# A change to a kernel

A Trainium2 kernel in raw Bass. Each change is traced through the code before it is run; then its result is given, and at the end why.

## The inputs

From the reference program:

~~~python
kernel_name = 'mk_gnn_preln_d2_gnn_r8_20d13c'
~~~

The reference program's inputs, by name, type and shape:

~~~text
x: float32 [1250, 512]
src: int32 [20000]
dst: int32 [20000]
L0_gnn_norm1_g: float32 [512]
L0_gnn_norm1_b: float32 [512]
L0_gnn_norm2_g: float32 [512]
L0_gnn_norm2_b: float32 [512]
L0_gnn_W_conv: float32 [512, 512]
L0_gnn_b_conv: float32 [512]
L0_gnn_Wq: float32 [512, 512]
L0_gnn_Wk: float32 [512, 512]
L0_gnn_Wv: float32 [512, 512]
L0_gnn_Wo: float32 [512, 512]
L0_gnn_proj: float32 [256, 64]
L1_gnn_eps: float32 []
L1_gnn_W1: float32 [512, 1024]
L1_gnn_b1: float32 [1024]
L1_gnn_g1: float32 [1024]
L1_gnn_be1: float32 [1024]
L1_gnn_W2: float32 [1024, 512]
L1_gnn_b2: float32 [512]
L1_gnn_g2: float32 [512]
L1_gnn_be2: float32 [512]
~~~

## The kernel

This version passes the check below. Parts that the changes do not touch are left out, as marked.

~~~python
from contextlib import ExitStack
import concourse.bass as bass
from concourse import mybir
F32 = mybir.dt.float32
F32R = mybir.dt.float32r
F16 = mybir.dt.float16
F8 = mybir.dt.float8e4
I32 = mybir.dt.int32
U8 = mybir.dt.uint8
ALU = mybir.AluOpType
ACT = mybir.ActivationFunctionType
AX = mybir.AxisListType
P = 128
KIB = 1024
N, D, HID, E = 1250, 512, 1024, 20000
HEADS, DH, M, MAXN = 8, 64, 256, 256
LN_EPS = BN_EPS = 1e-5
KEPS = 1e-6
T = 10
L = N // T
FB = D // P
HB = HID // P
CH = 125
NCH = E // CH
G = 8
Q = 4
W = 50
NW = N // W
HW = W // 2
NH = 2 * NW
HALF = T * HW
CODES = 2 * HALF
BIG = 16
CHUNK_ORDER = (0, 2, 1, 3, 5, 4, 6, 7)
FIRST_HALF, SECOND_HALF = 5, 2
CHUNK_COLS = [(0 if j < FIRST_HALF else HALF, CODES if j >= SECOND_HALF else HALF) for j in range(G)]
COLS = [(0, 450), (450, 400), (850, 400)]
NC = len(COLS)
Y_TILES = [(0, 1), (1, 2), (2, 4), (4, 6), (6, 8), (8, 10)]
Y_PIECES = [(a * L, b * L) for a, b in Y_TILES]
Y_OF = [next(j for j, (a, b) in enumerate(Y_TILES) if a <= i < b) for i in range(T)]
WIN_SHIFT, WIN_MUL = 17, 5243
TILE_SHIFT, TILE_MUL = 17, 1049
assert all(d * WIN_MUL >> WIN_SHIFT == d // HW and d * TILE_MUL >> TILE_SHIFT == d // L for d in range(N))
assert NCH == 160 and L * T == N and W * NW == N and CODES <= 512 and BIG * CH <= 2048
PARAMS = [("n1g", FB), ("n1b", FB), ("n2g", FB), ("n2b", FB), ("bc", FB),
          ("b1", HB), ("g1", HB), ("be1", HB), ("b2", FB), ("g2", FB), ("be2", FB)]
NPAR = sum(n for _, n in PARAMS)
# ... lines 49 to 51 left out
SLOTS = [s.split() for s in (
# ... lines 53 to 56 left out
SQ_AT, SPLIT_AT, H_AT = 2, 6, 6
LONE_FROM = 8
COUNT_BANK = [t % 2 if t < LONE_FROM else 0 for t in range(NW)]
COUNT_PREV = [max((u for u in range(t) if COUNT_BANK[u] == COUNT_BANK[t]), default=None) for t in range(NW)]
LAST_IN_1 = max(t for t in range(NW) if COUNT_BANK[t])
assert len(SLOTS) == NW + 1
LAST = "A31 D2 A02 A12 A22 A32".split()
A1_FIRST = [(f, c) for f in (0, 1) for c in range(NC)]
A1_REST = [(f, c) for c in range(NC) for f in (2, 3)]
PAIR_BANKS = {f"UK{g}": (2, 3) for g in range(4)} | {f"{u}{g}": (4, 5) for g in range(4) for u in ("UQ", "QT")}
LONE_BANKS = {name: bank for bank, names in enumerate((
# ... lines 68 to 71 left out
LAST_BANKS = (6, 0, 1, 2, 3, 7)
assert len(LAST_BANKS) == len(LAST)
def plan_banks():
    place, used = {}, [0] * 8
    def take(name, bank):
        place[name] = (bank, used[bank])
        used[bank] += 1
    take("codes", 2)
    take("ranges", 3)
    for slot in SLOTS:
        for name in slot:
            if name in PAIR_BANKS:
                for bank in PAIR_BANKS[name]:
                    take(f"{name}.{bank % 2}", bank)
            elif name in LONE_BANKS:
                take(name, LONE_BANKS[name])
    for name, bank in zip(LAST, LAST_BANKS):
        take(name, bank)
    for n, (f, c) in enumerate(A1_FIRST):
        take(f"B{f}{c}", n)
    take("x0", 6)
    take("x1", 7)
    for i in range(T):
        if i >= 2:
            take(f"x{i}", 6)
        take(f"g{i}", 7)
    for n, (f, c) in enumerate(A1_REST):
        take(f"B{f}{c}", n)
    n = 6
    for b in range(HB):
        for c in range(NC):
            take(f"Z{b}{c}", n % 8)
            n += 1
    n = 0
    for f in range(FB):
        for c in range(NC):
            take(f"U{f}{c}", n % 6)
            n += 1
        for j in range(3):
            take(f"out{f}{j}", 6 + (3 * f + j) % 2)
    take("spare", 0)
    return place
PLACE = plan_banks()
W1_AT = (3, 7)
RAW = [name for slot in SLOTS for name in slot if name[0] == "A"]
OUT_TILES = [(0, 4), (4, 8), (8, 10)]
class Own:
    def __init__(self, eng, sem):
        self.eng, self.sem, self.n = eng, sem, 0
    def mark(self, ins):
        self.n += 1
        ins.then_inc(self.sem, 1)
        return self.n
    def after(self, n):
        self.eng.wait_ge(self.sem, n)
    def step(self, ins):
        self.after(self.mark(ins))
def gnn_kernel(nc, x, src, dst, params, eps, w_conv, wq, wk, wv, wo, proj, w1, w2, out):
    with ExitStack() as ctx:
        sems = {}
        def sem(name):
            if name not in sems:
                sems[name] = ctx.enter_context(nc.semaphore(name))
            return sems[name]
        def place(name, shape, dt, kib):
            pad = nc.sbuf_tensor(name + "_at", [P, int(kib * KIB)], U8)
            pad.__enter__()
            it = nc.sbuf_tensor(name, shape, dt)
            t = it.__enter__()
            it.__exit__(None, None, None)
            pad.__exit__(None, None, None)
            return t
# ... lines 144 to 176 left out
        mv_f = place("mv_f", [P, HB, 2], F32, 86.84375)
        mv_row = place("mv_row", [L, T, 2], F32, 86.90625)
        bn_tmp = place("bn_tmp", [P, 2, HB], F32, 87)
        bn_s = place("bn_s", [P, HB], F32, 87.09375)
        bn_t = place("bn_t", [P, HB], F32, 87.125)
# ... lines 182 to 192 left out
        AT = place("AT", [L, T, N], F16, 8)
# ... lines 194 to 199 left out
        S = place("S", [CH, 2, P, G], F16, 128.5)
# ... lines 201 to 208 left out
        HR = T
        hring = place("hring", [L, HR, D], F32, 182.25)
        x_in = [place(f"x_in{n}", [L, 2, D], F32, at) for n, at in enumerate((45, 49, 53, 57, 61))]
        def x_tile(i):
            return x_in[i // 2][:, i % 2, :]
# ... lines 214 to 239 left out
        x1 = place("x1", [L, T, D], F32, 154)
# ... lines 241 to 251 left out
        ur = place("ur", [P, 2, N], F32, 138)
        orr = place("orr", [P, 2, N], F32, 174)
        banks = [ctx.enter_context(nc.psum_tensor(f"bank{i}", [P, 512], F32)) for i in range(8)]
        full = [sem(f"full{i}") for i in range(8)]
        free = [sem(f"free{i}") for i in range(8)]
        def open_group(eng, name):
            bank, turn = PLACE[name]
            if turn:
                eng.wait_ge(free[bank], turn)
            return banks[bank]
        def close_group(ins, name):
            ins.then_inc(full[PLACE[name][0]], 1)
        def read_group(eng, name):
            bank, turn = PLACE[name]
            eng.wait_ge(full[bank], turn + 1)
            return banks[bank]
        def free_group(ins, name):
            ins.then_inc(free[PLACE[name][0]], 1)
        def counts_of(t):
            return banks[COUNT_BANK[t]][0:L, 0:CODES].rearrange("p (h a b) -> p h a b", h=2, a=T)
        def at_of(A, t):
            return A[:, :, t * W:(t + 1) * W].rearrange("p a (h b) -> p h a b", h=2)
        def heads_of(name):
            g = int(name[2])
            return 2 * g, 2 * g + 1
        def pcol(name, k=0, n=1):
            return par[:, PAR0[name] + k:PAR0[name] + k + n]
        x_t = x.rearrange("(t l) d -> t l d", l=L)
        out_t = out.rearrange("(t l) d -> l t d", l=L)
        dst_t, src_t = (a.rearrange("(c e) -> c e", e=CH) for a in (dst, src))
        def w_t(w):
            return w.rearrange("(k p) n -> p k n", p=P)
        ROWS = (slice(0, 112), slice(112, L))
        def load_x(eng, pair):
            i = 2 * pair
            for r in ROWS:
                eng.dma_start(x_in[pair][r], x_t[i:i + 2].rearrange("t l d -> l t d")[r])\
                   .then_inc(sem(f"d_x{pair}"), 16)
        NCONST = 16
        block = ctx.enter_context(nc.Block())
        @block.sync
        def _(sp):
            for a, d in enumerate((dst_t, src_t)):
                sp.dma_start(edge[:, a, 0, :], d[0:P, :]).then_inc(sem("d_edge"), 16)
            sp.wait_ge(sem("s_epad"), 1)
            for a, d in enumerate((dst_t, src_t)):
                sp.dma_start(edge[0:NCH - P, a, 1, :], d[P:NCH, :]).then_inc(sem("d_edge"), 16)
            load_x(sp, 0)
            load_x(sp, 1)
            sp.dma_start(wB[:], w_t(wk)).then_inc(sem("d_wB"), 16)
            load_x(sp, 2)
            sp.dma_start(wA[:], w_t(wq)).then_inc(sem("d_wA"), 16)
            load_x(sp, 3)
            load_x(sp, 4)
            sp.dma_start(wC[:], w_t(w_conv)).then_inc(sem("d_wC"), 16)
            sp.wait_ge(full[PLACE["K1"][0]], PLACE["K1"][1] + 1)
            sp.dma_start(wB[:], w_t(wv)).then_inc(sem("d_wB"), 16)
            sp.wait_ge(full[PLACE["Q1"][0]], PLACE["Q1"][1] + 1)
            sp.dma_start(wA[:], w_t(wo)).then_inc(sem("d_wA"), 16)
            sp.wait_ge(full[PLACE["WO1"][0]], PLACE["WO1"][1] + 1)
            for half in range(2):
                for r in ROWS:
                    sp.dma_start(x1[r, 5 * half:5 * half + 5, :], x_t[5 * half:5 * half + 5].rearrange("t l d -> l t d")[r])\
                      .then_inc(sem(f"d_x1{half}"), 16)
            sp.dma_start(w1_s[:], w_t(w1)[:, 0:2, :]).then_inc(sem("d_w1"), 16)
            sp.wait_ge(sem("s_w1"), 1)
            sp.dma_start(w1_s[:], w_t(w1)[:, 2:4, :]).then_inc(sem("d_w1"), 16)
            sp.wait_ge(sem("s_w1"), 2)
            for f in range(FB):
                if f == 1:
                    sp.wait_ge(sem("s_x1h"), T)
                    sp.wait_ge(sem("s_hlb"), T)
                    sp.wait_ge(full[PLACE["g9"][0]], PLACE["g9"][1] + 1)
                if f == 2:
                    sp.wait_ge(full[PLACE["Z72"][0]], PLACE["Z72"][1] + 1)
                sp.dma_start(w2_s[f][:], w_t(w2)[:, :, f * P:(f + 1) * P]).then_inc(sem(f"d_w2{f}"), 16)
            for f in range(FB):
                for j, (t0, t1) in enumerate(OUT_TILES):
                    sp.wait_ge(sem("s_out"), 3 * f + j + 1)
                    for r in ROWS:
                        sp.dma_start(out_t[r, t0:t1, f * P:(f + 1) * P], x1[r, t0:t1, f * P:(f + 1) * P])\
                          .then_inc(sem("d_out"), 16)
            sp.wait_ge(sem("d_out"), 16 * FB * len(OUT_TILES) * len(ROWS))
        @block.gpsimd
        def _(pool):
            own = Own(pool, sem("own_pool"))
            pool.memset(edge[:, :, 1, :], 0).then_inc(sem("s_epad"), 1)
            c = sem("s_const")
            own.step(pool.memset(ident[:], 0.0))
            pool.affine_select(out=ident[:], in_=ident[:], compare_op=ALU.not_equal, fill=1.0, base=0,
                               pattern=[[-1, P]], channel_multiplier=1).then_inc(c, 1)
            pool.iota(win_of_lane[:], [[0, 1]], base=0, channel_multiplier=1,
# ... lines 344 to 367 left out
            pool.memset(ATlo_all[:].bitcast(I32), 0).then_inc(sem("s_atlo0"), 1)
            def row_scales(i, n, done):
                s, b = ln_s[:, i:i + n], ln_b[:, i:i + n]
                own.step(pool.tensor_tensor(s, ln_tmp[:, 0, i:i + n], minus_half[0:L, 0:n], ALU.pow))
                pool.tensor_tensor(b, ln_tmp[:, 1, i:i + n], s, ALU.mult).then_inc(done, 1)
            def inverse_root(k, done):
                pool.tensor_tensor(bn_tmp[:, 1, k:k + 1], var_eps[:, k:k + 1], minus_half[:, 0:1], ALU.pow).then_inc(done, 1)
            def batch_scales(k, n, g, b, done):
                s, t = bn_s[:, k:k + n], bn_t[:, k:k + n]
                own.step(pool.tensor_tensor(bn_tmp[:, 1, k:k + n], var_eps[:, k:k + n], minus_half[:, 0:n], ALU.pow))
                own.step(pool.tensor_tensor(s, bn_tmp[:, 1, k:k + n], g, ALU.mult))
                own.step(pool.tensor_tensor(bn_tmp[:, 0, k:k + n], mv_f[:, k:k + n, 0], s, ALU.mult))
                pool.tensor_tensor(t, b, bn_tmp[:, 0, k:k + n], ALU.subtract).then_inc(done, 1)
            for pair in range(T // 2):
                pool.wait_ge(sem("s_mv"), pair + 1)
# ... lines 383 to 393 left out
            def add_rows(i):
                pool.wait_ge(sem("s_hb"), i + 1)
                pool.wait_ge(sem("s_hhb"), i + 1)
                pool.tensor_tensor(x1[:, i, :], x1[:, i, :], hring1[:, i % 3, :], ALU.add).then_inc(sem("s_x1h"), 1)
            for i in range(T):
                pool.wait_ge(sem("s_mvb"), i + 1)
# ... lines 400 to 405 left out
            def low_agg1(order):
                nonlocal n
                for f, ci in order:
                    c0, w = COLS[ci]
                    pool.wait_ge(sem("s_agh1"), n + 1)
                    pool.tensor_tensor(agg_lo[:, f, c0:c0 + w], aggf[:, n % 4, 0:w],
                                       agg_hi[:, f, c0:c0 + w].bitcast(F32), ALU.subtract)\
                        .then_inc(sem("s_agl1"), 1)
                    n += 1
            low_agg1(A1_FIRST)
            low_agg1(A1_REST)
            def low_z(b):
                pool.wait_ge(sem("s_ah"), b + 1)
                pool.tensor_tensor(a_lo[:, b, :], zr[:, b % 2, :], a_hi[:, b, :].bitcast(F32), ALU.subtract)\
                    .then_inc(sem("s_al"), 1)
# ... lines 421 to 427 left out
                batch_scales(f, 1, pcol("g2", f), pcol("be2", f), sem("s_bnu"))
            pool.wait_ge(sem("s_mvu"), FB)
            inverse_root(FB - 1, sem("s_rootu"))
        @block.scalar
        def _(act):
            act.wait_ge(sem("s_const"), NCONST)
            act.activation(neg_id[:], ident[:], ACT.Copy, scale=-1.0).then_inc(sem("s_negid"), 1)
            act.dma_start(par_r[:], params).then_inc(sem("d_par"), 16)
            for a in range(2):
                act.dma_start(proj_d[:, :, a * DH:(a + 1) * DH], proj.rearrange("(a p) d -> p a d", p=P))\
                   .then_inc(sem("d_par"), 16)
            act.dma_start(eps_col[:], eps.broadcast_to([P, 1])).then_inc(sem("d_par"), 16)
            def copy(o, i, scale=1.0):
                return act.activation(o, i, ACT.Copy, scale=scale)
            def rows_T(i):
                ps = read_group(act, f"hT{i}")
                free_group(copy(hT[:, :, i * L:(i + 1) * L],
                                ps[:, 0:FB * L].rearrange("p (f l) -> p f l", f=FB)), f"hT{i}")
            def rows(i):
                act.wait_ge(sem(f"d_x{i // 2}"), 32)
                act.wait_ge(sem("s_rs"), i // 2 + 1)
                act.activation(hring[:, i % HR, :], x_tile(i), ACT.Relu,
                               bias=ln_b[:, i:i + 1], scale=ln_s[:, i:i + 1]).then_inc(sem("s_h"), 1)
            SCALE = float(DH) ** -0.25
            def attention(name):
# ... lines 453 to 520 left out
            def normed(i):
                act.wait_ge(sem("s_bn1"), 1)
                if i >= 2:
                    act.wait_ge(sem("s_hns"), i - 1)
                act.wait_ge(free[PLACE[f"hT{i}"][0]], PLACE[f"hT{i}"][1] + 1)
                for f in range(FB):
                    ins = act.activation(hn[:, i % 2, f, :], hT[:, f, i * L:(i + 1) * L], ACT.Identity,
                                         bias=bn_t[:, f:f + 1], scale=bn_s[:, f:f + 1])
                ins.then_inc(sem("s_hn"), 1)
            def conv_weights():
                act.wait_ge(sem("d_wC"), 16)
                act.activation(sqr[:], wC[:], ACT.Square, accum_out=ssq[:]).then_inc(sem("s_ssq"), 1)
            def conv_weights_high():
                act.wait_ge(sem("s_wscale"), 1)
                act.activation(wC_hi[:], wC[:], ACT.Identity, scale=wscale[:, 0:1]).then_inc(sem("s_wch"), 1)
            def conv_high(i):
                ps = read_group(act, f"G{i}")
                copy(hh[:, i, :], ps[0:L, :]).then_inc(sem("s_gh"), 1)
            def conv_low(i):
                act.wait_ge(sem("s_res"), i + 1)
                free_group(copy(hl[:, i, :], banks[PLACE[f"G{i}"][0]][0:L, :]), f"G{i}")
# ... lines 542 to 550 left out
            def counts_out(name):
                c = int(name[-1])
                c0, w = COLS[c]
                ps = read_group(act, name)
                if name[0] == "D":
                    free_group(copy(rdb[:, c0:c0 + w], ps[:, 0:w]), name)
                else:
                    n = RAW.index(name)
                    if n >= 2:
                        act.wait_ge(sem("s_raw"), n - 1)
                    free_group(copy(raw[:, n % 2, 0:w], ps[:, 0:w]), name)
            def late(name):
                return name[:2] in ("UQ", "MX")
# ... lines 564 to 603 left out
            def rows_T1(i):
                ps = read_group(act, f"g{i}")
                free_group(copy(hT[:, :, i * L:(i + 1) * L],
                                ps[:, 0:FB * L].rearrange("p (f l) -> p f l", f=FB)), f"g{i}")
            for i in range(T):
# ... lines 609 to 613 left out
                act.activation(hring1[:, i % 3, :], x1[:, i, :], ACT.Relu,
                               bias=ln_b[:, i:i + 1], scale=ln_s[:, i:i + 1]).then_inc(sem("s_hb"), 1)
                act.activation(hh[:, i, :], x1[:, i, :], ACT.Relu,
                               bias=ln_b[:, i:i + 1], scale=ln_s[:, i:i + 1]).then_inc(sem("s_hhb"), 1)
                if i:
                    rows_T1(i - 1)
# ... lines 620 to 625 left out
            def high_agg1(order):
                nonlocal n
                for f, ci in order:
                    c0, w = COLS[ci]
                    act.wait_ge(sem("s_agf1"), n + 1)
                    copy(agg_hi[:, f, c0:c0 + w], aggf[:, n % 4, 0:w]).then_inc(sem("s_agh1"), 1)
                    n += 1
            high_agg1(A1_FIRST)
            high_agg1(A1_REST)
            def z_out(b, ci):
                c0, w = COLS[ci]
                if ci == 0 and b >= 2:
                    act.wait_ge(sem("s_al"), b - 1)
                ps = read_group(act, f"Z{b}{ci}")
                ins = act.activation(zr[:, b % 2, c0:c0 + w], ps[:, 0:w], ACT.Identity, bias=pcol("b1", b))
                free_group(ins, f"Z{b}{ci}")
            def z_norm(b):
                act.wait_ge(sem("s_bnz"), b + 1)
                for c0, w in [(0, N)] if b < HB - 1 else COLS:
                    z = zr[:, b % 2, c0:c0 + w]
                    act.activation(z, z, ACT.Relu, bias=bn_t[:, b:b + 1], scale=bn_s[:, b:b + 1])\
                       .then_inc(sem("s_a"), 1)
            def w2_high(f):
                act.wait_ge(sem(f"d_w2{f}"), 16)
                if f == 1:
                    act.wait_ge(full[PLACE["Z72"][0]], PLACE["Z72"][1] + 1)
                copy(w2_hi[f][:], w2_s[f][:]).then_inc(sem("s_w2h"), 1)
# ... lines 653 to 656 left out
                z_out(b, 1)
                z_out(b, 2)
                if b == 1:
                    w2_high(0)
            z_norm(HB - 1)
            w2_high(1)
            def u_out(f, ci):
                c0, w = COLS[ci]
                ps = read_group(act, f"U{f}{ci}")
                ins = act.activation(ur[:, f % 2, c0:c0 + w], ps[:, 0:w], ACT.Identity, bias=pcol("b2", f))
                free_group(ins, f"U{f}{ci}")
            def u_norm(f):
                act.wait_ge(sem("s_bnu"), f + 1)
                if f >= 2:
                    act.wait_ge(full[PLACE[f"out{f - 2}2"][0]], PLACE[f"out{f - 2}2"][1] + 1)
                for j, (t0, t1) in enumerate(OUT_TILES):
                    if f == FB - 1 and j == 1:
                        continue
                    act.activation(orr[:, f % 2, t0 * L:t1 * L], ur[:, f % 2, t0 * L:t1 * L], ACT.Relu,
                                   bias=bn_t[:, f:f + 1], scale=bn_s[:, f:f + 1]).then_inc(sem(f"s_o{j}"), 1)
            for f in range(FB):
                u_out(f, 0)
                if f:
                    u_norm(f - 1)
                u_out(f, 1)
                u_out(f, 2)
                if f == 0:
                    w2_high(2)
                    w2_high(3)
            u_norm(FB - 1)
        @block.vector
        def _(dve):
            own = Own(dve, sem("own_dve"))
            dve.wait_ge(sem("d_edge"), 64)
            own.mark(dve.tensor_scalar(quo[:, 0], edge[:, 0], float(WIN_MUL), None, ALU.mult))
            own.step(dve.tensor_scalar(quo[:, 1], edge[:, 1], float(TILE_MUL), None, ALU.mult))
            own.mark(dve.tensor_scalar(quo[:, 0], quo[:, 0], WIN_SHIFT, None, ALU.logical_shift_right))
            own.step(dve.tensor_scalar(quo[:, 1], quo[:, 1], TILE_SHIFT, None, ALU.logical_shift_right))
            own.mark(dve.scalar_tensor_tensor(code_r[:, 0], quo[:, 0], float(HALF - HW), edge[:, 0], ALU.mult, ALU.add))
            own.mark(dve.scalar_tensor_tensor(code_r[:, 2], quo[:, 1], float(-L), edge[:, 1], ALU.mult, ALU.add))
# ... lines 697 to 700 left out
            def row_terms(i):
                dve.tensor_scalar(ln_tmp[:, 0, i:i + 1], mv_row[:, i, 1:2], LN_EPS, None, ALU.add)
                return dve.tensor_scalar(ln_tmp[:, 1, i:i + 1], mv_row[:, i, 0:1], -1.0, None, ALU.mult)
            def row_stats(i):
                dve.wait_ge(sem(f"d_x{i // 2}"), 32)
                own.step(dve.bn_stats(st_row[:, i % 2, :], x_tile(i)))
                own.step(dve.bn_aggr(mv_row[:, i, :], st_row[:, i % 2, :]))
                ins = row_terms(i)
                if i % 2:
                    ins.then_inc(sem("s_mv"), 1)
# ... lines 711 to 721 left out
            free_group(ins, "ranges")
            dve.wait_ge(free[PLACE["ranges"][0]], PLACE["ranges"][1] + 1)
            own.step(dve.tensor_tensor(sel[:, 0, :], sel[:, 1, :], chunk_down[:], ALU.mult))
            own.step(dve.tensor_tensor(sel[:, 1, :], sel[:, 1, :], chunk_up[:], ALU.mult))
# ... lines 726 to 733 left out
            def window_rows():
                ps = read_group(dve, "RG")
                own.step(dve.tensor_copy(win_p[:], ps[0:NW, 0:4]))
                dve.sem_inc(free[PLACE["RG"][0]], 1)
                lo0, hi0, lo1, hi1 = (win_p[:, k:k + 1] for k in range(4))
                own.mark(dve.scalar_tensor_tensor(win_f[:, 0:1], hi1, float(FIRST_HALF - G), hi0, ALU.add, ALU.max))
                own.mark(dve.scalar_tensor_tensor(win_f[:, 1:2], lo0, float(SECOND_HALF), lo1, ALU.add, ALU.subtract))
                own.step(dve.tensor_scalar(win[:, 0:1], lo0, 0.0, None, ALU.add))
                own.step(dve.scalar_tensor_tensor(win_f[:, 2:3], win_f[:, 0:1], float(-FIRST_HALF), lo0, ALU.add, ALU.subtract))
                own.step(dve.scalar_tensor_tensor(win[:, 1:2], win_f[:, 2:3], 0.0, win_f[:, 1:2], ALU.max, ALU.max))
                dve.sem_inc(sem("s_ranges"), 1)
            def lanes(slot, c):
                a = slo[:, bass.ds(c, G)].unsqueeze(1).broadcast_to([CH, P, G])
                dve.tensor_tensor(S[:, slot], iota_lane[0:CH], a, ALU.is_equal)
            def one_hot(slot, t, c, j, a, b):
                return dve.tensor_scalar(ring[:, slot, j, a:b], iota_code[0:CH, a:b], code[:, bass.ds(c + j, 1)],
                                         float(-CODES * t), ALU.subtract, ALU.is_equal)
            dve.wait_ge(free[PLACE["codes"][0]], PLACE["codes"][1] + 1)
            n_raw = [0]
            def attention(name):
                if name == "P":
                    ps = read_group(dve, name)
                    own.mark(dve.tensor_reduce(most[:], ps[0:1, 32:32 + NH], AX.X, ALU.max))
                    free_group(dve.tensor_copy(diag[:], ps[:, 0:32].rearrange("p (a n h) -> p a h n", a=2, n=2)), name)
                    dve.wait_ge(free[PLACE[name][0]], PLACE[name][1] + 1)
                elif name[:2] == "UK":
                    for j, h in enumerate(heads_of(name)):
# ... lines 761 to 764 left out
                elif name[:2] == "MX":
# ... lines 766 to 770 left out
                    dve.scalar_tensor_tensor(nbk[:, 2 * g:2 * g + 2, :], diag[:, 1, 2 * g:2 * g + 2, :], -1.0,
                                             kmaxall[:, 2 * g:2 * g + 2].unsqueeze(2).broadcast_to([P, 2, 2]),
                                             ALU.mult, ALU.subtract).then_inc(sem("s_nbk"), 1)
                elif name[:2] == "UQ":
                    for j, h in enumerate(heads_of(name)):
                        ps = read_group(dve, f"{name}.{j}")
                        own.step(dve.tensor_reduce(qmax[:, h, :], ps[:].rearrange("p (n m) -> p n m", n=2), AX.X, ALU.max))
                        dve.scalar_tensor_tensor(nbq[:, h, :], diag[:, 0, h, :], -1.0, qmax[:, h, :],
                                                 ALU.mult, ALU.subtract).then_inc(sem("s_nbq"), 1)
                elif name[0] == "O":
                    g = int(name[1])
# ... lines 782 to 790 left out
                elif name[0] == "D":
# ... lines 792 to 796 left out
                    else:
                        dve.wait_ge(free[PLACE[name][0]], PLACE[name][1] + 1)
                        ps = d
                    own.step(dve.tensor_scalar(d, ps, 1.0, wscale[:, 0:1], ALU.max, ALU.mult))
# ... lines 801 to 814 left out
            n_deg = [0]
            def feature_stats(f, ci, ap):
                return dve.bn_stats(st_f[:, f, ci, :], ap)
            def tile_stats(i):
                dve.wait_ge(free[PLACE[f"hT{i}"][0]], PLACE[f"hT{i}"][1] + 1)
                for f in range(FB):
                    own.mark(dve.bn_stats(st_1[:, f, i, :], hT[:, f, i * L:(i + 1) * L]))
            def normed_parts(i):
                dve.wait_ge(sem("s_hn"), i + 1)
                if i == 0:
                    dve.wait_ge(sem("s_wcl"), 1)
                if i >= 2:
                    dve.wait_ge(full[PLACE[f"G{i - 2}"][0]], PLACE[f"G{i - 2}"][1] + 1)
                own.step(dve.tensor_copy(hn_hi[:, i % 2], hn[:, i % 2]))
                dve.tensor_tensor(hn_lo[:, i % 2], hn[:, i % 2], hn_hi[:, i % 2], ALU.subtract).then_inc(sem("s_hns"), 1)
            def feature_moments(f):
                return dve.bn_aggr(mv_f[:, f, :], st_f[:, f].rearrange("p c s -> p (c s)"))
            def feature_terms(f, n):
                return dve.tensor_scalar(var_eps[:, f:f + n], mv_f[:, f:f + n, 1], BN_EPS, None, ALU.add)
# ... lines 834 to 843 left out
            def low_counts(t):
                if t == 0:
                    dve.wait_ge(sem("s_atlo0"), 1)
                with dve.If_lt(big_r, span_r):
                    dve.wait_ge(sem("s_at"), t + 1)
                    dve.tensor_tensor(at_of(ATlo, t), counts_of(t), at_of(AT, t), ALU.subtract, saturate=False)\
                       .then_inc(sem(f"s_lo{t % 2}"), 1)
                with dve.Else():
                    dve.wait_ge(sem("s_win"), t + 1)
                    dve.sem_inc(sem(f"s_lo{t % 2}"), 1)
            def load_range(t):
                dve.load([lo_r[t % 2], out_r[t % 2]], win[t:t + 1, :])
            def first_lanes(t):
                if t >= 2:
                    dve.wait_ge(sem("s_win"), t - 1)
                lanes(t % 2, dve.snap(lo_r[t % 2], min_val=0, max_val=NCH - 1))
            def first_chunks(t):
                lo = dve.snap(lo_r[t % 2], min_val=0, max_val=NCH - 1)
                for n, j in enumerate(CHUNK_ORDER):
                    ins = one_hot(t % 2, t, lo, j, *CHUNK_COLS[j])
                    if n % Q == Q - 1:
                        ins.then_inc(sem("s_hot"), 1)
                dve.reg_add(made, made, 1)
# ... lines 867 to 881 left out
            def mean_rows(name):
# ... lines 883 to 889 left out
                if name in RAW:
                    dve.wait_ge(free[PLACE[name][0]], PLACE[name][1] + 1)
                    dve.tensor_tensor(tmp, raw[:, RAW.index(name) % 2, 0:w], rdb[:, c0:c0 + w], ALU.mult)\
                       .then_inc(sem("s_raw"), 1)
                    dve.wait_ge(sem("s_raw"), RAW.index(name) + 1)
                else:
                    ps = read_group(dve, name)
                    free_group(dve.tensor_tensor(tmp, ps[:, 0:w], rdb[:, c0:c0 + w], ALU.mult), name)
                    dve.wait_ge(free[PLACE[name][0]], PLACE[name][1] + 1)
                own.mark(dve.scalar_tensor_tensor(hT[:, f, c0:c0 + w], tmp, neg_bc[:, f:f + 1], hT[:, f, c0:c0 + w],
                                                  ALU.max, ALU.add))
# ... lines 901 to 909 left out
            def piece(name):
                if name[0] == "A":
                    mean_rows(name)
                elif name[0] not in "GR":
                    attention(name)
                if name == "WO1":
                    att_in[0] = True
                    own.after(own.n)
                    for early in RAW:
                        f, ci = int(early[1]), int(early[2])
                        if early in held:
                            own.mark(feature_stats(f, ci, hT[:, f, COLS[ci][0]:sum(COLS[ci])]))
# ... lines 922 to 956 left out
                if t == SPLIT_AT:
                    normed_parts(0)
                if 0 < t - H_AT - 1 < T:
                    normed_parts(t - H_AT - 1)
                for name in SLOTS[t]:
                    piece(name)
            low_counts(NW - 1)
            for name in SLOTS[NW] + LAST:
                piece(name)
            def last_scales(k, g, b, root, done):
                own.mark(dve.scalar_tensor_tensor(bn_tmp[:, 0, k:k + 1], mv_f[:, k, 0:1], -1.0, g, ALU.mult, ALU.mult))
                dve.wait_ge(root, 1)
                own.step(dve.tensor_tensor(bn_s[:, k:k + 1], bn_tmp[:, 1, k:k + 1], g, ALU.mult))
                own.step(dve.scalar_tensor_tensor(bn_t[:, k:k + 1], bn_tmp[:, 1, k:k + 1], bn_tmp[:, 0, k:k + 1], b,
                                                  ALU.mult, ALU.add))
                dve.sem_inc(done, 1)
            dve.wait_ge(sem("d_par"), 64)
            own.mark(dve.tensor_scalar(eps1[:], eps_col[:], 1.0, None, ALU.add))
            k, y = FB - 1, hT[:, FB - 1, 0:L]
            last_scales(k, pcol("n2g", k), pcol("n2b", k), sem("s_root2"), sem("s_bn2"))
            dve.tensor_scalar(y, y, bn_s[:, k:k + 1], bn_t[:, k:k + 1], ALU.mult, ALU.add).then_inc(sem("s_ynd"), 1)
            def low_rows(i):
                dve.wait_ge(sem("s_hb"), i + 1)
                dve.wait_ge(sem("s_hhb"), i + 1)
                dve.tensor_tensor(hl[:, i, :], hring1[:, i % 3, :], hh[:, i, :], ALU.subtract)\
                   .then_inc(sem("s_hlb"), 1)
            for i in range(T):
# ... lines 984 to 987 left out
                free_group(ins, f"x{i}")
                dve.wait_ge(free[PLACE[f"x{i}"][0]], PLACE[f"x{i}"][1] + 1)
                own.step(dve.bn_stats(st_row[:, i % 2, :], x1[:, i, :]))
                own.step(dve.bn_aggr(mv_row[:, i, :], st_row[:, i % 2, :]))
# ... lines 992 to 1002 left out
            for k, (f, ci) in enumerate(A1_FIRST + A1_REST):
                c0, w = COLS[ci]
                if k == 0:
                    dve.wait_ge(free[7], PLACE["g9"][1] + 1)
                ps = read_group(dve, f"B{f}{ci}")
                if k >= 4:
                    dve.wait_ge(sem("s_agl1"), k - 3)
                ins = dve.scalar_tensor_tensor(aggf[:, k % 4, 0:w], hT[:, f, c0:c0 + w], eps1[:, 0:1],
                                               ps[:, 0:w], ALU.mult, ALU.add).then_inc(sem("s_agf1"), 1)
                dve.wait_ge(sem("s_agf1"), k + 1)
                dve.sem_inc(free[PLACE[f"B{f}{ci}"][0]], 1)
            def z_stats(b, ci):
                c0, w = COLS[ci]
                bank, turn = PLACE[f"Z{b}{ci}"]
                dve.wait_ge(free[bank], turn + 1)
                own.mark(feature_stats(b, ci, zr[:, b % 2, c0:c0 + w]))
            def z_high(b):
                dve.wait_ge(sem("s_a"), b + 1)
                dve.tensor_copy(a_hi[:, b, :], zr[:, b % 2, :]).then_inc(sem("s_ah"), 1)
            def w2_low(f):
                dve.wait_ge(sem("s_w2h"), f + 1)
                dve.tensor_tensor(w2_lo[f][:], w2_s[f][:], w2_hi[f][:].bitcast(F32), ALU.subtract)\
                   .then_inc(sem("s_w2"), 1)
# ... lines 1026 to 1037 left out
                dve.wait_ge(sem("s_a"), HB + ci)
                z, hi = zr[:, (HB - 1) % 2, c0:c0 + w], a_hi[:, HB - 1, c0:c0 + w]
                own.step(dve.tensor_copy(hi, z))
                dve.tensor_tensor(a_lo[:, HB - 1, c0:c0 + w], z, hi.bitcast(F32), ALU.subtract)\
                   .then_inc(sem("s_al_last"), 1)
            w2_low(1)
            dve.wait_ge(sem("s_x1h"), T)
            def out_add(f, pieces):
                for j in pieces:
                    t0, t1 = OUT_TILES[j]
                    ps = read_group(dve, f"out{f}{j}")
                    o = x1[:, t0:t1, f * P:(f + 1) * P]
                    u = ps[0:L, 0:(t1 - t0) * P].rearrange("p (t d) -> p t d", d=P)
                    own.step(dve.scalar_tensor_tensor(o, u, 0.0, o, ALU.max, ALU.add))
                    dve.sem_inc(free[PLACE[f"out{f}{j}"][0]], 1)
                    dve.sem_inc(sem("s_out"), 1)
            for f in range(FB):
                for ci in range(NC):
                    c0, w = COLS[ci]
                    bank, turn = PLACE[f"U{f}{ci}"]
                    dve.wait_ge(free[bank], turn + 1)
                    own.mark(feature_stats(f, ci, ur[:, f % 2, c0:c0 + w]))
                    if f and ci:
                        out_add(f - 1, ((0, 1), (2,))[ci - 1])
                own.after(own.n)
                own.step(feature_moments(f))
                feature_terms(f, 1).then_inc(sem("s_mvu"), 1)
                if f == FB - 1:
                    last_scales(f, pcol("g2", f), pcol("be2", f), sem("s_rootu"), sem("s_bnu"))
                if f == 0:
                    w2_low(2)
                    w2_low(3)
            f, (t0, t1) = FB - 1, OUT_TILES[1]
            dve.wait_ge(full[PLACE[f"out{f - 2}2"][0]], PLACE[f"out{f - 2}2"][1] + 1)
            dve.tensor_scalar(orr[:, f % 2, t0 * L:t1 * L], ur[:, f % 2, t0 * L:t1 * L], bn_s[:, f:f + 1],
                              bn_t[:, f:f + 1], ALU.mult, ALU.add).then_inc(sem("s_o1"), 1)
            out_add(f, range(3))
        @block.tensor
        def _(pe):
            def mm(o, l, r, start, stop):
                return pe.matmul(o, l, r, start=start, stop=stop, skip_group_check=True)
            pe.wait_ge(sem("s_const"), NCONST)
            pe.wait_ge(sem("s_prep"), 1)
            rest = NCH - P
            ps = open_group(pe, "codes")
            for a, k in enumerate((1, 2)):
# ... lines 1084 to 1093 left out
            def turn_rows(i, rows, slots, h_done, name):
                pe.wait_ge(sem(h_done), i + 1)
                ps = open_group(pe, name)
                for f in range(FB):
                    ins = pe.transpose(ps[:, f * L:(f + 1) * L], rows[:, i % slots, f * P:(f + 1) * P], ident[0:L, 0:L])
                close_group(ins, name)
            def split3(ps, w, wts, acts, ks):
                (w_hi, w_lo), (x_hi, x_lo) = wts, acts
                n = 0
                for k in ks:
                    for a, b in ((w_hi, x_hi), (w_hi, x_lo), (w_lo, x_hi)):
                        ins = mm(ps[:, 0:w], a(k), b(k), n == 0, n == 3 * len(ks) - 1)
                        n += 1
                return ins
            def aggregate(kind, blocks, ci):
                c0, w = COLS[ci]
                groups = []
                for f in blocks:
                    ps, fs = open_group(pe, f"{kind}{f}{ci}"), slice(f * P, (f + 1) * P)
                    groups.append((ps[:, 0:w],
                                   [(h[:, k, fs], AT[:, k, c0:c0 + w]) for k in range(T) for h in (hh, hl)],
                                   [(h[:, k, fs], ATlo[:, k, c0:c0 + w]) for k in range(T) for h in (hh, hl)]))
                for f, ins in zip(blocks, accumulate(groups)):
                    close_group(ins, f"{kind}{f}{ci}")
            hT_ready = [False]
            def released(name):
                bank, turn = PLACE[name]
                pe.wait_ge(free[bank], turn + 1)
            def low_done(windows):
                pe.wait_ge(sem("s_lo0"), (windows + 1) // 2)
                pe.wait_ge(sem("s_lo1"), windows // 2)
# ... lines 1125 to 1313 left out
            def count(ps, t, j, a, b, start, stop):
                return mm(ps[:, a:b], S[:, t % 2, :, j], ring[:, t % 2, j, a:b], start, stop)
# ... lines 1316 to 1350 left out
            def agg1_rows(k):
                pe.wait_ge(sem("s_hlb"), k + 1)
                for f, ci in A1_FIRST:
                    c0, w = COLS[ci]
                    name = f"B{f}{ci}"
                    ps = open_group(pe, name) if k == 0 else banks[PLACE[name][0]]
                    fs = slice(f * P, (f + 1) * P)
                    mm(ps[:, 0:w], hh[:, k, fs], AT[:, k, c0:c0 + w], k == 0, False)
                    ins = mm(ps[:, 0:w], hl[:, k, fs], AT[:, k, c0:c0 + w], False, k == T - 1)
                    if k == T - 1:
                        close_group(ins, name)
            def agg1_extra():
                pe.wait_ge(sem("s_hlb"), T)
                with pe.If_lt(big_r, most_r):
                    for f, ci in A1_FIRST:
                        c0, w = COLS[ci]
                        fs = slice(f * P, (f + 1) * P)
                        for k in range(T):
                            for h in (hh, hl):
                                mm(banks[PLACE[f"B{f}{ci}"][0]][:, 0:w], h[:, k, fs], ATlo[:, k, c0:c0 + w], False, False)
                pe.end_ifs()
            def y_done(i, f):
                if f == FB - 1 and i == 0:
                    pe.wait_ge(sem("s_ynd"), 1)
                else:
                    pe.wait_ge(sem("s_yna"), (1, 2, 3 if i == 0 else 4, 4 + Y_OF[i])[f])
            def keep_busy(n, ps):
                for _ in range(n):
                    mm(ps[:, 0:COLS[0][1]], ones16[:], iota_code[:, 0:COLS[0][1]], True, True)
# ... lines 1380 to 1400 left out
            for b in range(HB):
                for ci in range(NC):
                    c0, w = COLS[ci]
                    if b == 0:
                        pe.wait_ge(sem("s_agl1"), len(A1_FIRST) + 2 * (ci + 1))
                    ps = open_group(pe, f"Z{b}{ci}")
                    bs = slice(b * P, (b + 1) * P)
                    ins = split3(ps, w, (lambda k: w1_hi[:, k, bs], lambda k: w1_lo[:, k, bs]),
                                 (lambda k: agg_hi[:, k, c0:c0 + w], lambda k: agg_lo[:, k, c0:c0 + w]), range(FB))
                    close_group(ins, f"Z{b}{ci}")
            def out_rows(f, pieces):
                for j in pieces:
                    t0, t1 = OUT_TILES[j]
                    pe.wait_ge(sem(f"s_o{j}"), f + 1)
                    ps = open_group(pe, f"out{f}{j}")
                    for i in range(t0, t1):
                        ins = pe.transpose(ps[0:L, (i - t0) * P:(i - t0 + 1) * P],
                                           orr[:, f % 2, i * L:(i + 1) * L], ident[:])
                    close_group(ins, f"out{f}{j}")
            for f in range(FB):
                pe.wait_ge(sem("s_w2"), f + 1)
                if f == 0:
                    for k in range(HB):
# ... lines 1424 to 1434 left out
                    continue
                for ci in range(NC):
                    c0, w = COLS[ci]
                    ps = open_group(pe, f"U{f}{ci}")
                    ins = split3(ps, w, (lambda k: w2_hi[f][:, k, :], lambda k: w2_lo[f][:, k, :]),
                                 (lambda k: a_hi[:, k, c0:c0 + w], lambda k: a_lo[:, k, c0:c0 + w]), range(HB))
                    close_group(ins, f"U{f}{ci}")
                    if ci:
                        out_rows(f - 1, ((0, 1), (2,))[ci - 1])
            keep_busy(20, open_group(pe, "spare"))
            out_rows(FB - 1, range(3))
def kernel(**inputs):
    import numpy as _np
    import concourse.bacc as _bacc
    from concourse import mybir as _mybir
    from concourse.bass_utils import run_bass_kernel_spmd as _run
    def get(name):
        return _np.ascontiguousarray(inputs[name])
    p0, p1 = "L0_gnn_", "L1_gnn_"
    names = [p0 + "norm1_g", p0 + "norm1_b", p0 + "norm2_g", p0 + "norm2_b", p0 + "b_conv",
             p1 + "b1", p1 + "g1", p1 + "be1", p1 + "b2", p1 + "g2", p1 + "be2"]
    arrays = {
        "x": get("x"), "src": get("src"), "dst": get("dst"),
        "params": _np.concatenate([get(n) for n in names]).reshape(NPAR, P),
        "eps": get(p1 + "eps").reshape(1, 1),
        "w_conv": get(p0 + "W_conv"), "wq": get(p0 + "Wq"), "wk": get(p0 + "Wk"), "wv": get(p0 + "Wv"),
        "wo": get(p0 + "Wo"), "proj": get(p0 + "proj"), "w1": get(p1 + "W1"), "w2": get(p1 + "W2"),
    }
    nc = _bacc.Bacc("TRN2", target_bir_lowering=False, num_devices=1)
    args = {k: nc.dram_tensor(k, a.shape, _mybir.dt.from_np(a.dtype), kind="ExternalInput").ap()
            for k, a in arrays.items()}
    o = nc.dram_tensor("out", (N, D), _mybir.dt.float32, kind="ExternalOutput").ap()
    gnn_kernel(nc, out=o, **args)
    r = _run(nc, [arrays], core_ids=[0])
    return r.results[0]["out"]
~~~

## The check

Each version is built for the chip and then run in the instruction-level simulator with its race detector on. The run must end, and the outputs must be finite and agree with the reference within bounds. A version can fail by a data race, a semaphore race, a deadlock, NaN or inf, wrong values, a read of memory that it has not written, or a refusal by the build. The simulator fills memory that was never written with NaN and refuses most reads of bytes that still belong to an earlier tile.

## Change 1, to the kernel above

~~~diff
--- before.py
+++ after.py
@@ -107,14 +107,21 @@
         for c in range(NC):
             take(f"U{f}{c}", n % 6)
             n += 1
-        for j in range(3):
+        for j in range(len(OUT_TILES) if f < FB - 1 else 0):
             take(f"out{f}{j}", 6 + (3 * f + j) % 2)
-    take("spare", 0)
+    for j, bank in enumerate(END_BANKS):
+        take(f"out{FB - 1}{j}", bank)
     return place
-PLACE = plan_banks()
 W1_AT = (3, 7)
 RAW = [name for slot in SLOTS for name in slot if name[0] == "A"]
 OUT_TILES = [(0, 4), (4, 8), (8, 10)]
+END_TILES = [(0, 2), (2, 4), (4, 6), (6, 8), (8, 10)]
+END_ORDER, END_BANKS, END_DVE = (1, 0, 3, 2, 4), (7, 0, 1, 2, 6), (1, 3)
+def out_tiles(f):
+    return END_TILES if f == FB - 1 else OUT_TILES
+def out_order(f):
+    return END_ORDER if f == FB - 1 else range(len(OUT_TILES))
+PLACE = plan_banks()
 class Own:
     def __init__(self, eng, sem):
         self.eng, self.sem, self.n = eng, sem, 0
@@ -287,6 +294,10 @@
             for r in ROWS:
                 eng.dma_start(x_in[pair][r], x_t[i:i + 2].rearrange("t l d -> l t d")[r])\
                    .then_inc(sem(f"d_x{pair}"), 16)
+        def store(eng, f, j, r):
+            t0, t1 = out_tiles(f)[j]
+            eng.dma_start(out_t[r, t0:t1, f * P:(f + 1) * P], x1[r, t0:t1, f * P:(f + 1) * P])\
+               .then_inc(sem("d_out"), 16)
         NCONST = 16
         block = ctx.enter_context(nc.Block())
         @block.sync
@@ -326,12 +337,11 @@
                     sp.wait_ge(full[PLACE["Z72"][0]], PLACE["Z72"][1] + 1)
                 sp.dma_start(w2_s[f][:], w_t(w2)[:, :, f * P:(f + 1) * P]).then_inc(sem(f"d_w2{f}"), 16)
             for f in range(FB):
-                for j, (t0, t1) in enumerate(OUT_TILES):
-                    sp.wait_ge(sem("s_out"), 3 * f + j + 1)
-                    for r in ROWS:
-                        sp.dma_start(out_t[r, t0:t1, f * P:(f + 1) * P], x1[r, t0:t1, f * P:(f + 1) * P])\
-                          .then_inc(sem("d_out"), 16)
-            sp.wait_ge(sem("d_out"), 16 * FB * len(OUT_TILES) * len(ROWS))
+                for n, j in enumerate(out_order(f)):
+                    sp.wait_ge(sem("s_out"), 3 * f + n + 1)
+                    for r in ROWS if f < FB - 1 else ROWS[:1]:
+                        store(sp, f, j, r)
+            sp.wait_ge(sem("d_out"), 16 * len(ROWS) * sum(len(out_tiles(f)) for f in range(FB)))
         @block.gpsimd
         def _(pool):
             own = Own(pool, sem("own_pool"))
@@ -663,17 +673,20 @@
             def u_out(f, ci):
                 c0, w = COLS[ci]
                 ps = read_group(act, f"U{f}{ci}")
+                if f == FB - 1:
+                    act.wait_ge(sem("s_end_stats"), ci + 1)
                 ins = act.activation(ur[:, f % 2, c0:c0 + w], ps[:, 0:w], ACT.Identity, bias=pcol("b2", f))
                 free_group(ins, f"U{f}{ci}")
             def u_norm(f):
                 act.wait_ge(sem("s_bnu"), f + 1)
                 if f >= 2:
                     act.wait_ge(full[PLACE[f"out{f - 2}2"][0]], PLACE[f"out{f - 2}2"][1] + 1)
-                for j, (t0, t1) in enumerate(OUT_TILES):
-                    if f == FB - 1 and j == 1:
+                for j, (t0, t1) in enumerate(out_tiles(f)):
+                    if f == FB - 1 and j in END_DVE:
                         continue
                     act.activation(orr[:, f % 2, t0 * L:t1 * L], ur[:, f % 2, t0 * L:t1 * L], ACT.Relu,
-                                   bias=bn_t[:, f:f + 1], scale=bn_s[:, f:f + 1]).then_inc(sem(f"s_o{j}"), 1)
+                                   bias=bn_t[:, f:f + 1], scale=bn_s[:, f:f + 1])\
+                       .then_inc(sem(f"s_o{j}" if f < FB - 1 else f"s_e{j}"), 1)
             for f in range(FB):
                 u_out(f, 0)
                 if f:
@@ -684,6 +697,9 @@
                     w2_high(2)
                     w2_high(3)
             u_norm(FB - 1)
+            for n, j in enumerate(END_ORDER):
+                act.wait_ge(sem("s_out"), 3 * (FB - 1) + n + 1)
+                store(act, FB - 1, j, ROWS[1])
         @block.vector
         def _(dve):
             own = Own(dve, sem("own_dve"))
@@ -963,8 +979,9 @@
             low_counts(NW - 1)
             for name in SLOTS[NW] + LAST:
                 piece(name)
-            def last_scales(k, g, b, root, done):
+            def last_scales(k, g, b, root, done, meanwhile=lambda: None):
                 own.mark(dve.scalar_tensor_tensor(bn_tmp[:, 0, k:k + 1], mv_f[:, k, 0:1], -1.0, g, ALU.mult, ALU.mult))
+                meanwhile()
                 dve.wait_ge(root, 1)
                 own.step(dve.tensor_tensor(bn_s[:, k:k + 1], bn_tmp[:, 1, k:k + 1], g, ALU.mult))
                 own.step(dve.scalar_tensor_tensor(bn_t[:, k:k + 1], bn_tmp[:, 1, k:k + 1], bn_tmp[:, 0, k:k + 1], b,
@@ -1044,34 +1061,49 @@
             dve.wait_ge(sem("s_x1h"), T)
             def out_add(f, pieces):
                 for j in pieces:
-                    t0, t1 = OUT_TILES[j]
+                    t0, t1 = out_tiles(f)[j]
                     ps = read_group(dve, f"out{f}{j}")
                     o = x1[:, t0:t1, f * P:(f + 1) * P]
                     u = ps[0:L, 0:(t1 - t0) * P].rearrange("p (t d) -> p t d", d=P)
-                    own.step(dve.scalar_tensor_tensor(o, u, 0.0, o, ALU.max, ALU.add))
+                    ins = dve.scalar_tensor_tensor(o, u, 0.0, o, ALU.max, ALU.add)
+                    if f == FB - 1:
+                        ins.then_inc(sem("s_out"), 1)
+                        continue
+                    own.step(ins)
                     dve.sem_inc(free[PLACE[f"out{f}{j}"][0]], 1)
                     dve.sem_inc(sem("s_out"), 1)
             for f in range(FB):
                 for ci in range(NC):
                     c0, w = COLS[ci]
                     bank, turn = PLACE[f"U{f}{ci}"]
-                    dve.wait_ge(free[bank], turn + 1)
-                    own.mark(feature_stats(f, ci, ur[:, f % 2, c0:c0 + w]))
-                    if f and ci:
+                    if f < FB - 1:
+                        dve.wait_ge(free[bank], turn + 1)
+                        own.mark(feature_stats(f, ci, ur[:, f % 2, c0:c0 + w]))
+                    else:
+                        ps = read_group(dve, f"U{f}{ci}")[:, 0:w]
+                        feature_stats(f, ci, ps).then_inc(sem("s_end_stats"), 1)
+                    if f and ci and (f, ci) != (FB - 1, NC - 1):
                         out_add(f - 1, ((0, 1), (2,))[ci - 1])
                 own.after(own.n)
+                if f == FB - 1:
+                    dve.wait_ge(sem("s_end_stats"), NC)
                 own.step(feature_moments(f))
                 feature_terms(f, 1).then_inc(sem("s_mvu"), 1)
                 if f == FB - 1:
-                    last_scales(f, pcol("g2", f), pcol("be2", f), sem("s_rootu"), sem("s_bnu"))
+                    own.step(dve.tensor_scalar(mv_f[:, f, 0:1], mv_f[:, f, 0:1], pcol("b2", f), None, ALU.add))
+                    last_scales(f, pcol("g2", f), pcol("be2", f), sem("s_rootu"), sem("s_bnu"),
+                                lambda: out_add(f - 1, (2,)))
                 if f == 0:
                     w2_low(2)
                     w2_low(3)
-            f, (t0, t1) = FB - 1, OUT_TILES[1]
+            f = FB - 1
             dve.wait_ge(full[PLACE[f"out{f - 2}2"][0]], PLACE[f"out{f - 2}2"][1] + 1)
-            dve.tensor_scalar(orr[:, f % 2, t0 * L:t1 * L], ur[:, f % 2, t0 * L:t1 * L], bn_s[:, f:f + 1],
-                              bn_t[:, f:f + 1], ALU.mult, ALU.add).then_inc(sem("s_o1"), 1)
-            out_add(f, range(3))
+            dve.wait_ge(free[PLACE[f"U{f}{NC - 1}"][0]], PLACE[f"U{f}{NC - 1}"][1] + 1)
+            for j in END_DVE:
+                t0, t1 = END_TILES[j]
+                dve.tensor_scalar(orr[:, f % 2, t0 * L:t1 * L], ur[:, f % 2, t0 * L:t1 * L], bn_s[:, f:f + 1],
+                                  bn_t[:, f:f + 1], ALU.mult, ALU.add).then_inc(sem(f"s_e{j}"), 1)
+            out_add(f, END_ORDER)
         @block.tensor
         def _(pe):
             def mm(o, l, r, start, stop):
@@ -1410,8 +1442,11 @@
                     close_group(ins, f"Z{b}{ci}")
             def out_rows(f, pieces):
                 for j in pieces:
-                    t0, t1 = OUT_TILES[j]
-                    pe.wait_ge(sem(f"s_o{j}"), f + 1)
+                    t0, t1 = out_tiles(f)[j]
+                    if f < FB - 1:
+                        pe.wait_ge(sem(f"s_o{j}"), f + 1)
+                    else:
+                        pe.wait_ge(sem(f"s_e{j}"), 1)
                     ps = open_group(pe, f"out{f}{j}")
                     for i in range(t0, t1):
                         ins = pe.transpose(ps[0:L, (i - t0) * P:(i - t0 + 1) * P],
@@ -1441,8 +1476,8 @@
                     close_group(ins, f"U{f}{ci}")
                     if ci:
                         out_rows(f - 1, ((0, 1), (2,))[ci - 1])
-            keep_busy(20, open_group(pe, "spare"))
-            out_rows(FB - 1, range(3))
+            keep_busy(12, open_group(pe, f"out{FB - 1}3"))
+            out_rows(FB - 1, END_ORDER)
 def kernel(**inputs):
     import numpy as _np
     import concourse.bacc as _bacc
~~~

### Trace

1. The diff, in order.
- `plan_banks`: three out groups for f<3; five for f=3 in `END_BANKS` (7,0,1,2,6); "spare" removed. `PLACE` is built later.
- New `store`; SP stores both row parts for f<3 and only `ROWS[:1]` for f=3. The final `d_out` wait is recomputed.
- ACT: `u_out(3, ci)` waits on new `s_end_stats`; `u_norm(3)` does pieces 0, 2, 4 and signals `s_e{j}`; ACT stores `ROWS[1]`.
- DVE: `last_scales` takes `meanwhile`; `out_add` for f=3 signals `s_out` directly; stats of f=3 come from PSUM instead of `ur`; the b2 mean is added; pieces 1 and 3 are scaled on DVE.
- PE: `out_rows` waits on `s_e{j}`; `keep_busy(12)` runs in the bank of out33.

2. Does the module still load? `out_tiles`, `END_TILES` and `END_BANKS` stand before `PLACE = plan_banks()`, and the function body reads them only when called. Each of the five tiles is 2*128=256 fp32 columns, inside one 512-column bank. Closed.

3. Are the bank turns consistent? U groups take n%6: U20..U22 are banks 0,1,2 and U30..U32 are banks 3,4,5. Out groups: out20 is 6, out21 is 7, out22 is 6. The end order (1,0,3,2,4) gives banks 0,7,2,1,6. Bank 0 waits for ACT's free of U20, bank 7 for DVE's free of out21, bank 2 for U22, bank 1 for U21, and bank 6 for out22. All have one increment per turn. f=3's `out_add` drops the free increment, but no group follows it. `keep_busy` waits through `open_group` on bank 2; the later transposes of out33 go to the same bank on PE, where matmuls complete in program order, and only the last transpose increments full. Closed.

4. Do the two readers of U3x collide in a bank? DVE: `ps = read_group(dve, f"U{f}{ci}")[:, 0:w]`, then `.then_inc(sem("s_end_stats"), 1)`. ACT: `act.wait_ge(sem("s_end_stats"), ci + 1)` before its read. For ci=0 DVE reads bank 3, then ACT; meanwhile DVE may read bank 4. For ci=2 ACT waits for 3. The increment sits on the engine instruction, so it marks completion. No collision.

5. Is there a cycle? ACT `u_out(3,0)` needs DVE stats (3,0), which follow DVE's f=2 work, which needs ACT `u_out(2,*)`, already issued. DVE stats (3,1) need PE U31. Then `out_add(2,(0,1))` needs PE out20 and out21, which need `u_norm(2)`, which needs s_bnu 3 and stands after `u_out(3,0)`. That chain runs forward. `out_add(2,(2,))` in `meanwhile` needs out22, issued by PE after U32, with s_o2 at 3 already given. Pool's root depends only on s_mvu=4, incremented before `meanwhile`. No cycle.

6. Are the numbers right? The stats omit b2, and the variance is unaffected. `own.step(dve.tensor_scalar(mv_f[:, f, 0:1], ... pcol("b2", f) ... ALU.add))` repairs the mean before `last_scales` reads it. Its own wait covers the in-place write. `feature_moments` waits for `s_end_stats` 3, so st_f is complete. bn_tmp written before `meanwhile` is covered by the later own.step in `out_add` and in the scales. Piece 1 and 3 on DVE lack ReLU, but `out_add` applies max 0. Values hold.

7. Store counts: SP does 9*2+5=23, ACT does 5, total 28 DMAs, 448. The wait is 16*2*(9+5)=448. s_out reaches 9 after out22 and then 10..14 in END_ORDER; both storers wait 9+n+1 and store tile j of that order. The x1 read follows the completion of the fused add. Correct. ACT issues its stores through its own DMA queue, which is legal for a plain copy.

8. Which waits left with the DVE stats on `ur`? Formerly, for f=3, `dve.wait_ge(free[bank], turn + 1)` ran for each of banks 3, 4, 5. Those increments come from ACT's activation that writes `ur`. So s_bnu at 4 used to imply that all three writes of `ur[:, 1]` had completed. Now DVE reads PSUM and waits only for full.

9. Does DVE still see `ur` before reading it? It waits `free[PLACE["U32"]...]` before pieces 1 and 3. ACT is strict FIFO, so U32's increment covers U30 and U31; the passing `normed` does likewise with one increment after four activations. Cols 250:500 and 750:1000 are then written. This side closes.

10. Does ACT see its own writes? `u_out(3,1)` writes ur[:,1,450:850], `u_out(3,2)` writes 850:1250. Then `u_norm(3)` waits s_bnu>=4 and full of out12, and reads 0:250, 500:750, 1000:1250. What does s_bnu=4 imply? DVE: stats of PSUM, s_end_stats 3, moments, Pool's root, and out22. out22 implies s_o2=3, which ACT incremented in `u_norm(2)`, after `u_out(3,0)` but before `u_out(3,1)`. So 0:250 is covered. For 500:750 and 1000:1250 the chain never passes free[4] or free[5]. Indeed `u_out(3,2)` starts only after s_end_stats 3, in parallel with the DVE moments that lead to s_bnu. The full of out12 comes from a group transposed during f=2 and says nothing about it either.

11. Does ACT's queue order close that read after write? The Trainium skill's VectorE page says that pipeline draining does not make a same-engine read-after-write safe, and reports a ScalarE accumulator output read stale as the next scale operand; it also says that one intervening op removed the stale read, measured on DVE. Here `u_norm` piece 0 stands between the U32 write and the piece 2 read, so in time the data would very likely be there. That is timing, not a semaphore order. The printed code waits on a semaphore for its own results, for example `act.wait_ge(free[PLACE[f"hT{i}"][0]], ...)` in `normed` before reading hT that ACT wrote, and DVE's `own.step` chains. No line of ACT after `u_out(3,2)` waits for free[4] or free[5]. The pair stays unordered.

12. WAR checks: orr[:,1] of f=1 was read by out10..out12; ACT and DVE both wait full of out12. ur[:,1] of f=1 was read by DVE stats before s_bnu 2, which ACT saw in `u_norm(1)`. Both closed.

13. Weighing: banks, counts, values and progress hold. The remaining fault is ACT's unsynchronised read of ur[:, 1, 500:750] and 1000:1250 after its own writes, an order that was lost with the removed free waits. Since it is independent of the schedule, a detector that asks for semaphore order on one engine's read after write should report it on every run. The doubt is whether in-order execution on ACT is accepted as order. The forecast is a data race.

Verdict before the run: it fails with a data race (chance of passing: 30 in 100).

### Result

The version failed with a data race.

~~~text
RaceCondition: Single-core race (core 0)
READ(ur) without proper synchronization with prior op WRITE(ur) which is Activation instruction #301, but this READ is only synchronized with Activation instructions through #300.
Prior Instruction I-1052 : ACT Activation wait:S[s_end_stats]>=2 out=[dt.float32@ur_set+1700:[[2500, 128], [1, 400]]] in=[dt.float32@bank4_set:[[512, 128], [1, 400]], dt.float32@par_set+47:[[56, 128], [1, 1]], 1, 0] func=ActivationFunctionType.Identity  update:S[free4]++1
Current Instruction I-1059 : ACT Activation out=[dt.float32@orr_set+1750:[[2500, 128], [1, 250]]] in=[dt.float32@ur_set+1750:[[2500, 128], [1, 250]], dt.float32@bn_t_set+3:[[8, 128], [1, 1]], dt.float32@bn_s_set+3:[[8, 128], [1, 1]], 0] func=ActivationFunctionType.Relu  update:S[s_e2]++1
~~~

## Trying a fix

Step 10 found it: I-1052 is `u_out(3,1)` writing `ur` 1250+450=1700 onward, and I-1059 is piece 2 reading from 1250+500=1750. One wait on U32's free, placed before all pieces, completes #301 and the later write that piece 4 reads.

~~~diff
--- before.py
+++ after.py
@@ -682,4 +682,6 @@
                 if f >= 2:
                     act.wait_ge(full[PLACE[f"out{f - 2}2"][0]], PLACE[f"out{f - 2}2"][1] + 1)
+                if f == FB - 1:
+                    act.wait_ge(free[PLACE[f"U{f}{NC - 1}"][0]], PLACE[f"U{f}{NC - 1}"][1] + 1)
                 for j, (t0, t1) in enumerate(out_tiles(f)):
                     if f == FB - 1 and j in END_DVE:
~~~

The wait counts the increment on ACT's last write of `ur`; ACT works in order, so the U30 and U31 writes are complete too, and `normed` already relies on this form. The increment is issued earlier on the same engine, so no cycle arises. Counts and memory stay unchanged. What remains is a second fault hidden behind the first, in the end stores or the bank reuse; the traced counts make that unlikely. Chance of passing: 88 in 100.

The patched version passed the check.

The pass confirms that one wait on U32's `free` orders every earlier ACT write of `ur` that `u_norm(3)` reads; the patched version was not run on a chip. It cures the fault and keeps the PSUM statistics. Piece 0 reads only U30's columns, yet now waits for U32 as well. The pass does not show that waiting only from piece 2 on would do. No further place needed mending.

## Why change 1 failed

The rule behind the message: an ACT read needs a semaphore wait that covers ACT's own earlier write, or an explicit drain between the two. Before the change, DVE's waits on `free` ahead of its statistics on `ur` carried those writes into `s_bnu`. Whether a chip would be harmed is unsettled: the stale reads that the Trainium skill's VectorE page reports are between consecutive ops, and on DVE one op between removed them, while here U32's activation and piece 0 stand between I-1052 and I-1059.

The trace in hindsight. The forecast was right, and by the right cause. Steps 8 and 10 decided it and hold. Recounted: end banks 0, 7, 2, 1, 6; 23 + 5 = 28 stores and 448; `s_out` 10 to 14.

The doubt in step 13, whether in-order ACT execution alone counts as order, is settled for the checker: it does not. Step 9, that U32's increment covers U30 and U31, is borne out there: the patched version passes with that single wait on DVE and the same one on ACT. The pair on 1000:1250 was never reported by itself, and the patch covers it too.

To carry over. When a consumer's wait is dropped or moved, as here with its move from an SBUF buffer to the PSUM source, list what the old wait also ordered: here DVE's `free` waits were the only path that told ACT its own `ur` writes of U31 and U32 had completed.
